# Schedule of the key loads on the SP queue in the attention phase

A Trainium2 kernel in raw Bass, reviewed for correctness before it was run.

## The reference

~~~python
import numpy as np
import jax
import jax.numpy as jnp
def _softmax(x, axis=-1):
    return jax.nn.softmax(x, axis=axis)
def _gelu(x):
    return jax.nn.gelu(x, approximate=True)
def _silu(x):
    return jax.nn.silu(x)
def _sigmoid(x):
    return jax.nn.sigmoid(x)
def _layernorm(x, axis=-1, eps=1e-05):
    m = jnp.mean(x, axis=axis, keepdims=True)
    v = jnp.var(x, axis=axis, keepdims=True)
    return (x - m) / jnp.sqrt(v + eps)
def _scatter_add(tgt, idx, src, axis=0):
    return tgt.at[idx].add(src)
def _segment_sum(src, seg, n):
    return jax.ops.segment_sum(src, seg, n)
kernel_name = 'mk_decoder_preln_d1_seqx_r2_47a5e5'
def setup_inputs(seed: int=0):
    np.random.seed(seed)
    _w = jnp.asarray
    def _rec_inputs():
        import jax
        import jax.numpy as jnp
        _rk = jax.random.key(seed)
        x = -0.0003929 + 0.9999 * jax.random.normal(jax.random.fold_in(_rk, 1), (8, 224, 512), jnp.float32)
        _lenS = 224 - jax.random.randint(jax.random.fold_in(_rk, 7), (8,), 0, max(1, 224 // 4) + 1, jnp.int32)
        _lenS2 = 750 - jax.random.randint(jax.random.fold_in(_rk, 8), (8,), 0, max(1, 750 // 4) + 1, jnp.int32)
        _ctx_512P = jax.random.normal(jax.random.fold_in(_rk, 11), (8, 16, 256), jnp.float32)
        _ctx_512c = jax.random.dirichlet(jax.random.fold_in(_rk, 511), 0.3 * jnp.ones((16,), jnp.float32), (8, 750))
        _ctx_512t = jnp.einsum('bsk,bkd->bsd', _ctx_512c, _ctx_512P)
        _ctx_512t = _ctx_512t * jax.lax.rsqrt(jnp.mean(jnp.square(_ctx_512t)) + 1e-12) * 0.953939
        ctx_512 = -1.39393e-06 + 0.999914 * (_ctx_512t + 0.3 * jax.random.normal(jax.random.fold_in(_rk, 611), (8, 750, 256), jnp.float32))
        return (x, ctx_512)
    x, ctx_512 = _rec_inputs()
    def _L0_attn_setup():
        import jax, jax.numpy as jnp
        import numpy as np
        D_CONV = 4
        DT_RANK = 64
        D_STATE = 16
        def silu(v):
            return v * jax.nn.sigmoid(v)
        key = jax.random.key(seed)
        ks = jax.random.split(key, 10)
        B, L, d_model, d_inner = (2, 1024, 512, 1024)
        def nrm(k, shape, scale):
            return jax.random.normal(k, shape, dtype=jnp.float32) * scale
        A = jnp.tile(jnp.arange(1, D_STATE + 1, dtype=jnp.float32), (d_inner, 1))
        return {'x': nrm(ks[0], (B, L, d_model), 1.0), 'W_in': nrm(ks[1], (d_model, 2 * d_inner), d_model ** (-0.5)), 'conv_w': nrm(ks[2], (d_inner, D_CONV), D_CONV ** (-0.5)), 'conv_b': nrm(ks[3], (d_inner,), 0.02), 'W_x': nrm(ks[4], (d_inner, DT_RANK + 2 * D_STATE), d_inner ** (-0.5)), 'W_dt': nrm(ks[5], (DT_RANK, d_inner), DT_RANK ** (-0.5)), 'b_dt': nrm(ks[6], (d_inner,), 0.02), 'A_log': jnp.log(A), 'D': jnp.ones((d_inner,), dtype=jnp.float32), 'W_out': nrm(ks[7], (d_inner, d_model), d_inner ** (-0.5))}
    _L0_attn_all = _L0_attn_setup()
    _L0_attn_in = {k: v for k, v in _L0_attn_all.items() if k in ('W_in', 'conv_w', 'conv_b', 'W_x', 'W_dt', 'b_dt', 'A_log', 'D', 'W_out')}
    del _L0_attn_all
    def _L0_xattn_setup():
        import jax, jax.numpy as jnp
        import numpy as np
        HEADS = 16
        D_MODEL = 512
        IMG_MODEL = 256
        D_K = D_MODEL // HEADS
        key = jax.random.key(seed)
        ks = jax.random.split(key, 12)
        B, LQ, LKV = (8, 1024, 512)
        s_dm = 1.0 / np.sqrt(D_MODEL)
        s_im = 1.0 / np.sqrt(IMG_MODEL)
        return {'q': jax.random.normal(ks[0], (B, LQ, D_MODEL), jnp.float32), 'k': jax.random.normal(ks[1], (B, LKV, IMG_MODEL), jnp.float32), 'v': jax.random.normal(ks[2], (B, LKV, IMG_MODEL), jnp.float32), 'Wq': jax.random.normal(ks[3], (D_MODEL, D_MODEL), jnp.float32) * s_dm, 'bq': jnp.zeros((D_MODEL,), jnp.float32), 'Wk': jax.random.normal(ks[4], (IMG_MODEL, D_MODEL), jnp.float32) * s_im, 'bk': jnp.zeros((D_MODEL,), jnp.float32), 'Wv': jax.random.normal(ks[5], (IMG_MODEL, D_MODEL), jnp.float32) * s_im, 'bv': jnp.zeros((D_MODEL,), jnp.float32), 'Wo': jax.random.normal(ks[6], (D_MODEL, D_MODEL), jnp.float32) * s_dm, 'bo': jnp.zeros((D_MODEL,), jnp.float32)}
    _L0_xattn_all = _L0_xattn_setup()
    _L0_xattn_in = {k: v for k, v in _L0_xattn_all.items() if k in ('Wq', 'bq', 'Wk', 'bk', 'Wv', 'bv', 'Wo', 'bo')}
    del _L0_xattn_all
    def _L0_ffn_setup():
        import jax, jax.numpy as jnp
        import numpy as np
        key = jax.random.key(seed)
        ks = jax.random.split(key, 6)
        B, L, D, E = (4, 1024, 512, 4)
        H = 4 * D
        x = jax.random.normal(ks[0], (B, L, D), dtype=jnp.float32)
        rW1 = jax.random.normal(ks[1], (D, 2 * D), dtype=jnp.float32) * (2.0 / D) ** 0.5
        rb1 = jnp.zeros((2 * D,), dtype=jnp.float32)
        rW2 = jax.random.normal(ks[2], (2 * D, E), dtype=jnp.float32) * (2.0 / (2 * D)) ** 0.5
        rb2 = jnp.zeros((E,), dtype=jnp.float32)
        We1 = jax.random.normal(ks[3], (E, D, H), dtype=jnp.float32) * (2.0 / D) ** 0.5
        be1 = jnp.zeros((E, H), dtype=jnp.float32)
        We2 = jax.random.normal(ks[4], (E, H, D), dtype=jnp.float32) * (2.0 / H) ** 0.5
        be2 = jnp.zeros((E, D), dtype=jnp.float32)
        return {'x': x, 'rW1': rW1, 'rb1': rb1, 'rW2': rW2, 'rb2': rb2, 'We1': We1, 'be1': be1, 'We2': We2, 'be2': be2}
    _L0_ffn_all = _L0_ffn_setup()
    _L0_ffn_in = {k: v for k, v in _L0_ffn_all.items() if k in ('rW1', 'rb1', 'rW2', 'rb2', 'We1', 'be1', 'We2', 'be2')}
    del _L0_ffn_all
    return {'x': x, 'ctx_512': ctx_512, 'L0_attn_W_in': _L0_attn_in['W_in'], 'L0_attn_conv_w': _L0_attn_in['conv_w'], 'L0_attn_conv_b': _L0_attn_in['conv_b'], 'L0_attn_W_x': _L0_attn_in['W_x'], 'L0_attn_W_dt': _L0_attn_in['W_dt'], 'L0_attn_b_dt': _L0_attn_in['b_dt'], 'L0_attn_A_log': _L0_attn_in['A_log'], 'L0_attn_D': _L0_attn_in['D'], 'L0_attn_W_out': _L0_attn_in['W_out'], 'L0_xattn_Wq': _L0_xattn_in['Wq'], 'L0_xattn_bq': _L0_xattn_in['bq'], 'L0_xattn_Wk': _L0_xattn_in['Wk'], 'L0_xattn_bk': _L0_xattn_in['bk'], 'L0_xattn_Wv': _L0_xattn_in['Wv'], 'L0_xattn_bv': _L0_xattn_in['bv'], 'L0_xattn_Wo': _L0_xattn_in['Wo'], 'L0_xattn_bo': _L0_xattn_in['bo'], 'L0_ffn_rW1': _L0_ffn_in['rW1'], 'L0_ffn_rb1': _L0_ffn_in['rb1'], 'L0_ffn_rW2': _L0_ffn_in['rW2'], 'L0_ffn_rb2': _L0_ffn_in['rb2'], 'L0_ffn_We1': _L0_ffn_in['We1'], 'L0_ffn_be1': _L0_ffn_in['be1'], 'L0_ffn_We2': _L0_ffn_in['We2'], 'L0_ffn_be2': _L0_ffn_in['be2']}
def reference(x, ctx_512, L0_attn_W_in, L0_attn_conv_w, L0_attn_conv_b, L0_attn_W_x, L0_attn_W_dt, L0_attn_b_dt, L0_attn_A_log, L0_attn_D, L0_attn_W_out, L0_xattn_Wq, L0_xattn_bq, L0_xattn_Wk, L0_xattn_bk, L0_xattn_Wv, L0_xattn_bv, L0_xattn_Wo, L0_xattn_bo, L0_ffn_rW1, L0_ffn_rb1, L0_ffn_rW2, L0_ffn_rb2, L0_ffn_We1, L0_ffn_be1, L0_ffn_We2, L0_ffn_be2):
    import jax
    import jax.numpy as jnp
    def _L0_attn_ref(x, W_in, conv_w, conv_b, W_x, W_dt, b_dt, A_log, D, W_out):
        import jax, jax.numpy as jnp
        import numpy as np
        D_CONV = 4
        DT_RANK = 64
        D_STATE = 16
        def silu(v):
            return v * jax.nn.sigmoid(v)
        B, L, _ = x.shape
        d_inner = W_dt.shape[1]
        xz = x @ W_in
        xb, z = jnp.split(xz, 2, axis=-1)
        xp = jnp.pad(xb, ((0, 0), (D_CONV - 1, 0), (0, 0)))
        xc = sum((xp[:, k:k + L, :] * conv_w[:, k] for k in range(D_CONV))) + conv_b
        xb = silu(xc)
        x_dbl = xb @ W_x
        dt_low, Bm, Cm = jnp.split(x_dbl, [DT_RANK, DT_RANK + D_STATE], axis=-1)
        dt = jax.nn.softplus(dt_low @ W_dt + b_dt)
        A = -jnp.exp(A_log)
        def step(h, inp):
            dt_t, B_t, C_t, x_t = inp
            dA = jnp.exp(A * dt_t[..., None])
            h = h * dA + (x_t * dt_t)[..., None] * B_t[:, None, :]
            y = jnp.einsum('bdn,bn->bd', h, C_t)
            return (h, y)
        xs = (dt.swapaxes(0, 1), Bm.swapaxes(0, 1), Cm.swapaxes(0, 1), xb.swapaxes(0, 1))
        h0 = jnp.zeros((B, d_inner, D_STATE), dtype=x.dtype)
        _, ys = jax.lax.scan(step, h0, xs)
        y = ys.swapaxes(0, 1) + xb * D
        out = y * silu(z)
        return out @ W_out
    def _L0_xattn_ref(q, k, v, Wq, bq, Wk, bk, Wv, bv, Wo, bo):
        import jax, jax.numpy as jnp
        import numpy as np
        HEADS = 16
        D_MODEL = 512
        IMG_MODEL = 256
        D_K = D_MODEL // HEADS
        B, LQ, _ = q.shape
        LKV = k.shape[1]
        qh = (q @ Wq + bq).reshape(B, LQ, HEADS, D_K).transpose(0, 2, 1, 3)
        kh = (k @ Wk + bk).reshape(B, LKV, HEADS, D_K).transpose(0, 2, 1, 3)
        vh = (v @ Wv + bv).reshape(B, LKV, HEADS, D_K).transpose(0, 2, 1, 3)
        scale = 1.0 / np.sqrt(D_K)
        scores = jnp.einsum('bhqd,bhkd->bhqk', qh, kh) * scale
        attn = jax.nn.softmax(scores, axis=-1)
        out = jnp.einsum('bhqk,bhkd->bhqd', attn, vh)
        concat = out.transpose(0, 2, 1, 3).reshape(B, LQ, D_MODEL)
        return concat @ Wo + bo
    def _L0_ffn_ref(x, rW1, rb1, rW2, rb2, We1, be1, We2, be2):
        import jax, jax.numpy as jnp
        import numpy as np
        E = We1.shape[0]
        top_k = min(2, E)
        rh = jax.nn.gelu(x @ rW1 + rb1, approximate=False)
        router_logits = rh @ rW2 + rb2
        router_probs = jax.nn.softmax(router_logits, axis=-1)
        expert_weights, expert_indices = jax.lax.top_k(router_probs, top_k)
        one_hot = jax.nn.one_hot(expert_indices, E, dtype=x.dtype)
        token_mask = one_hot.sum(axis=2)
        combine_w = (one_hot * expert_weights[..., None]).sum(axis=2)
        out = jnp.zeros_like(x)
        for e in range(E):
            xi = x * token_mask[..., e:e + 1]
            h = jax.nn.gelu(xi @ We1[e] + be1[e], approximate=False)
            yo = h @ We2[e] + be2[e]
            out = out + yo * combine_w[..., e:e + 1]
        return out
    x = x + _L0_attn_ref(_layernorm(x, axis=-1), L0_attn_W_in, L0_attn_conv_w, L0_attn_conv_b, L0_attn_W_x, L0_attn_W_dt, L0_attn_b_dt, L0_attn_A_log, L0_attn_D, L0_attn_W_out)
    x = x + _L0_xattn_ref(_layernorm(x, axis=-1), ctx_512, ctx_512, L0_xattn_Wq, L0_xattn_bq, L0_xattn_Wk, L0_xattn_bk, L0_xattn_Wv, L0_xattn_bv, L0_xattn_Wo, L0_xattn_bo)
    x = x + _L0_ffn_ref(_layernorm(x, axis=-1), L0_ffn_rW1, L0_ffn_rb1, L0_ffn_rW2, L0_ffn_rb2, L0_ffn_We1, L0_ffn_be1, L0_ffn_We2, L0_ffn_be2)
    return x
_drawn_inputs = setup_inputs
def setup_inputs(seed=0):
    import zlib
    import numpy as np
    out = dict(_drawn_inputs(seed))
    spreads = {'L0_attn_D': (1.0, 0.2),
     'L0_xattn_bq': (0.0, 0.286),
     'L0_xattn_bk': (0.0, 2.0),
     'L0_xattn_bv': (0.0, 0.1),
     'L0_xattn_bo': (0.0, 0.1),
     'L0_ffn_rb1': (0.0, 0.1),
     'L0_ffn_rb2': (0.0, 0.1),
     'L0_ffn_be1': (0.0, 0.1),
     'L0_ffn_be2': (0.0, 0.1)}
    factors = {'L0_attn_b_dt': 5.519, 'L0_attn_conv_b': 2.842}
    for name, (base, spread) in spreads.items():
        noise = np.random.default_rng([zlib.crc32(name.encode()), seed]).standard_normal(out[name].shape)
        drawn = base * np.exp(spread * noise) if base else spread * noise
        out[name] = jnp.asarray(drawn.astype(out[name].dtype))
    for name, factor in factors.items():
        out[name] = (out[name] * factor).astype(out[name].dtype)
    return out
~~~

## The kernel before

This version failed with a data race:

~~~text
RaceCondition: Single-core race (core 0)
WRITE(t_k3) without proper synchronization with prior op WRITE(t_k3) that updates t_k_loaded1 to 16, but this WRITE only waited on t_k_loaded1 >= 0 since its last clear or decrement (16 increments before that are not counted). Both are SDMA packets (numbered per (queue, engine) ring, over the whole run, in the order their producers registered them): prior is packets on HWDGE queue of SP (qSPDynamicHW) engines 0,1,2,3,4,5,6,7,8,9,10,11,12,13,14,15 (#760 on engine 0); current is packets on HWDGE queue of SP (qSPDynamicHW) engines 0,1,2,3,4,5,6,7,8,9,10,11,12,13,14,15 (#764 on engine 0): same rin [cut]
Prior Instruction I-9225 :  SP DMACopy out=[dt.float32@t_k3_set+3000:[[6000, 32], [750, 4], [1, 750]]] in=[dt.float32@kh_d_set+96000:[[750, 32], [24000, 4], [1, 750]]] queue=qSPDynamicHW mode=Copy oob_is_err=True cce_op=AluOpType.bypass single_packet=False ant_dge_precooked=True  update:S[t_k_loaded1]+=16
Current Instruction I-9231 :  SP DMACopy out=[dt.float32@t_k3_set+3000:[[6000, 32], [750, 4], [1, 750]]] in=[dt.float32@kh_d_set+96000:[[750, 32], [24000, 4], [1, 750]]] queue=qSPDynamicHW mode=Copy oob_is_err=True cce_op=AluOpType.bypass single_packet=False ant_dge_precooked=True  update:S[t_k_loaded1]+=16
~~~

Parts that the change does not touch are left out, as marked.

~~~python
from contextlib import ExitStack
import concourse.bass as bass
from concourse import mybir
F32 = mybir.dt.float32
F32R = mybir.dt.float32r
I32 = mybir.dt.int32
U32 = mybir.dt.uint32
ALU = mybir.AluOpType
ACT = mybir.ActivationFunctionType
AX = mybir.AxisListType
P = 128
EPS = 1e-5
B, L, DM = 8, 224, 512
T = B * L
TT = 112
NT = T // TT
KC = DM // P
DI = 1024
CC = DI // P
TAPS = 4
R, NS = 64, 16
XR = R + 2 * NS
GB = 2
G = B // GB
GL = GB * L
TH = T // 2
TB = T // P
ITEMS = 2 * CC
PAD = 32
NSEG = 4
SEG = L // NSEG
SLOT = SEG + 2
FA = 30
FB = SLOT - FA
ROWS = 32
AT = 18
CTX, CD = 750, 256
CT = 125
NC = CTX // CT
CK = CD // P
HEADS, DK = 16, 32
HALF = CTX // 2
RH = 1024
RC = RH // P
E, H = 4, 2048
HC = H // P
SLOTS = T
GT = 2 * P
EG = SLOTS // GT
XS = (E * SLOTS // 512 + 1) * 512
def mamba_in(nc, x, W_in, conv_w, conv_b, W_x, W_dt, b_dt, ident_in, xb_d, z_d, dt_d, ut_d, bt_d, cs_d, xs_d):
    ctx = ExitStack()
    sems = []
    with ctx:
        def sb(name, shape, dt=F32):
            return ctx.enter_context(nc.sbuf_tensor("a_" + name, shape, dt))
        def sem(name):
            sems.append(nc.alloc_semaphore(name="a_" + name))
# ... lines 59 to 79 left out
        ps = ctx.enter_context(nc.psum_tensor("a_ps", [P, 8, 512], F32))
# ... lines 81 to 104 left out
        N_LOADS = 7
        UT_BANKS = ((6, 0, 4), (7, 4, 7))
# ... lines 107 to 415 left out
def state_space(nc, A_log, D, ident_in, xb_d, z_d, dt_d, ut_d, bt_d, cs_d, y_d, ctxT_in, Wk, bk, Wv, kh_d, kl_d, v_d):
    ctx = ExitStack()
    UNITS = B * CC
    HIGH, LOW = 0, 1
    with ctx:
        def sb(name, shape, dt=F32):
            return ctx.enter_context(nc.sbuf_tensor("s_" + name, shape, dt))
        def sem(name):
            return ctx.enter_context(nc.semaphore("s_" + name))
        ident = sb("ident", [P, P])
        mask = sb("mask", [3 * ROWS, ROWS])
        A = sb("A", [P, CC, NS])
# ... lines 428 to 442 left out
        ub = ctx.enter_context(nc.psum_tensor("s_ub", [P, 2, 1024], F32))
        yps = ctx.enter_context(nc.psum_tensor("s_yps", [P, 2, 512], F32))
        kvps = ctx.enter_context(nc.psum_tensor("s_kvps", [P, 2, 512], F32))
# ... lines 446 to 455 left out
        V_TILES = [(0, 1), (2, 3), (4,), (5,)]
# ... lines 457 to 663 left out
                        nc.vector.tensor_copy(slots(s)[:, :, 1], h[:, u % 2, k - 1, :, SLOT - 1]).then_inc(carry_done, 1)
                        dve.wait_ge(carry_done, (NSEG - 1) * u + k)
                    nc.vector.tensor_tensor_scan(h[:, u % 2, k].rearrange("p n t -> p (n t)"),
                                                 decay[:, u % 2, k].rearrange("p n t -> p (n t)"),
                                                 ub[:, s % 2, AT:AT + NS * SLOT], 0.0, ALU.mult, ALU.add).then_inc(scan_done, 1)
                    if k == 0 and u % 2 == 1:
                        low_keys(u - 1)
                    if k == 2 and u >= 2:
                        outputs(u - 2)
            for u in (UNITS - 2, UNITS - 1):
                outputs(u)
        @block.tensor
        def _(pe):
            def fill(s):
                u, k = s // NSEG, s % NSEG
                b = u // CC
                if u % 2 == 0 and k == 0:
                    pe.wait_ge(ut_loaded[u // 2 % 2], 96 * (u // 4 + 1))
                if u % CC == 0 and k == 0:
                    if b == 0:
                        pe.wait_ge(first_diag, 1)
                    else:
                        pe.wait_ge(diag_done, FA * b)
                if s >= 2:
                    pe.wait_ge(scan_done, s - 1)
                at = slots(s)
                for half, first, end in ((0, 0, 9), (0, 9, NS), (1, 0, 8), (1, 8, NS)):
                    width = FB if half else FA
                    ins = nc.tensor.matmul(at[:, first:end, half * FA:half * FA + width],
                                           ut[:, u // 2 % 2, 2 * k + half, u % 2 * P:u % 2 * P + P],
                                           diag[:, b % 2, 2 * k + half, first:end, 0:width], start=True, stop=True)
                ins.then_inc(fill_done, 1)
            def sums(u, states):
                if states[0] == 0:
                    pe.wait_ge(hc_done, NSEG * (u + 1))
                    if u >= 2:
                        pe.wait_ge(y_done, u - 1)
                for n in states:
                    ins = nc.tensor.matmul(yps[:, u % 2, 0:L], ident[:], hc[:, u % 2, :, n], start=(n == 0), stop=(n == NS - 1))
                if states[-1] == NS - 1:
                    ins.then_inc(sum_done, 1)
            def keys_values(u, pieces):
                b, q = u // CC, u % CC // 2
                if u % CC == 0 and pieces[0] == 0:
                    pe.wait_ge(ctx_loaded[b % 2], 16 * (b // 2 + 1))
                if u % 2 == 0:
                    if pieces[0] == 0 and u >= 1:
                        pe.wait_ge(v_done, NC * b + V_TILES[q][0])
                    for i in pieces:
                        a, k = i // 2, i % 2
                        ins = nc.tensor.matmul(kvps[:, a, 0:HALF], wk[:, k, q * P:(q + 1) * P],
                                               cxT[:, b % 2, k, a * HALF:(a + 1) * HALF], start=(k == 0), stop=(k == CK - 1))
                    if pieces[-1] == 3:
                        ins.then_inc(k_mm, 1)
                else:
                    if pieces[0] == 0:
                        pe.wait_ge(k_split, KC * b + q + 1)
                    for i in pieces:
                        if i // 2 < len(V_TILES[q]):
                            t, k = V_TILES[q][i // 2], i % 2
                            ins = nc.tensor.matmul(kvps[0:CT, t % 2], cxT[:, b % 2, k, t * CT:(t + 1) * CT], wv[:, k],
                                                   start=(k == 0), stop=(k == CK - 1))
                            if k == 1:
                                ins.then_inc(v_mm, 1)
            fill(0)
            fill(1)
            pe.wait_ge(consts, 16 * 5)
            for u in range(UNITS):
                for k in range(NSEG):
                    if k == 0 and u >= 2:
                        sums(u - 2, range(12, NS))
                    if k >= 1 and u >= 1:
                        sums(u - 1, range(4 * k - 4, 4 * k))
                    if k >= 1:
                        keys_values(u, (range(0, 1), range(1, 2), range(2, 4))[k - 1])
                    if NSEG * u + k + 2 < NSEG * UNITS:
                        fill(NSEG * u + k + 2)
            sums(UNITS - 2, range(12, NS))
            sums(UNITS - 1, range(NS))
def attention(nc, x, kh_d, kl_d, v_d, y_d, W_out, Wq, bq, bv, Wo, bo, rW1, rb1, rW2, rb2, ident_in,
              q_d, x2_d, xn_d, logits_d):
    ctx = ExitStack()
    STEPS = B * HEADS
    EVEN = HALF + 1
    LAG, PV_LAG, SUM_LAG = 3, 7, 8
    ROWS3 = 3 * DK
    PT = 6
    PARTS = ((0, kh_d), (1, kl_d), (2, kh_d))
    TURN_BANK, PV_BANK, BANK5, BANK6 = 2, 7, 5, 6
    with ctx:
        def sb(name, shape, dt=F32):
            return ctx.enter_context(nc.sbuf_tensor("t_" + name, shape, dt))
        def sem(name):
            return ctx.enter_context(nc.semaphore("t_" + name))
        ident = sb("ident", [P, P])
        wout, wq = sb("wout", [P, CC, DM]), sb("wq", [P, KC, DM])
        wo, rw1, rw2 = sb("wo", [P, KC, DM]), sb("rw1", [P, KC, RH]), sb("rw2", [P, RC, E])
        bqc, bvc, rb1c = sb("bqc", [P, KC]), sb("bvc", [P, KC]), sb("rb1c", [P, RC])
        bor, rb2r = sb("bor", [P, DM]), sb("rb2r", [P, E])
        onehot = sb("onehot", [ROWS3 + 2, 2])
        ones = sb("ones", [CT, DK])
        gT = sb("gT", [P, CC, L])
        xt = sb("xt", [TT, 2, DM])
        xb = sb("xb", [TT, 2, 2, DM])
        k3 = sb("k3", [ROWS3 + 2, 2, 4, CTX], F32R)
        q3 = sb("q3", [ROWS3 + 2, 2, HEADS, L], F32R)
        v = sb("v", [CT, NC, DM])
        qh, ql = sb("qh", [P, 2, L], F32R), sb("ql", [P, 2, L], F32R)
        xn = [sb("xn1", [TT, 2, DM]), sb("xn2", [TT, 2, DM])]
        xnT = [sb("xnT1", [P, KC, L]), sb("xnT2", [P, KC, L])]
        nmax = sb("nmax", [TT, 2, HEADS])
        pT = sb("pT", [CT, PT, NC, L])
        part = sb("part", [CT, 3, L])
        rsum = sb("rsum", [CT, PT, L])
        rinv, o = sb("rinv", [P, L]), sb("o", [P, L])
        oT = sb("oT", [P, KC, L])
        rh = sb("rh", [P, RC, L])
        lg = sb("lg", [TT, B, 2, E])
        st, mv, rstd = sb("st", [TT, 4, 6]), sb("mv", [TT, 4, 2]), sb("rstd", [TT, 2, 2])
        ps = ctx.enter_context(nc.psum_tensor("t_ps", [P, 8, 512], F32))
        first_loaded, w_loaded, rest_loaded, g_loaded, x_loaded, q_loaded = (
            sem(n) for n in ("first_loaded", "w_loaded", "rest_loaded", "g_loaded", "x_loaded", "q_loaded"))
        k_loaded, q_stored = ([sem(f"{n}{i}") for i in range(2)] for n in ("k_loaded", "q_stored"))
        v_loaded = [sem(f"v_loaded{j}") for j in range(KC)]
        x2_stored, xn_stored, lg_stored = sem("x2_stored"), sem("xn_stored"), sem("lg_stored")
        ones_set, rows_zeroed, rows_set, q_scaled = (sem(n) for n in ("ones_set", "rows_zeroed", "rows_set", "q_scaled"))
        score_mm, max_done, turn_mm, turn_done = (sem(n) for n in ("score_mm", "max_done", "turn_mm", "turn_done"))
        st_mm, exp_done, sum_step, sum_done = (sem(n) for n in ("st_mm", "exp_done", "sum_step", "sum_done"))
        pv_mm, sums_mm, rinv_done, o_read, o_done = (sem(n) for n in ("pv_mm", "sums_mm", "rinv_done", "o_read", "o_done"))
        out_mm, x1_done, x1b_done, wo_mm, x2_done = (sem(n) for n in ("out_mm", "x1_done", "x1b_done", "wo_mm", "x2_done"))
        stat, mv_done, var, std, rstd_done, xn_done, xn_mm, xn_turned = (
            [sem(f"{n}{w}") for w in (1, 2)] for n in ("stat", "mv", "var", "std", "rstd", "xn", "xn_mm", "xn_turned"))
        q_mm, q_high, q_low = sem("q_mm"), sem("q_high"), sem("q_low")
        rh_mm, rh_pre, rh_done, lg_mm, lg_done = (sem(n) for n in ("rh_mm", "rh_pre", "rh_done", "lg_mm", "lg_done"))
        N_W, N_REST = 4, 6
        def among(n, count):
            return 0 <= n < count
        def batches(n):
            return min(max(n, 0), B)
        def steps():
            for it in range(-1, B + 2):
                for sl in range(HEADS):
                    yield it, sl, it * HEADS + sl
        block = ctx.enter_context(nc.Block())
        @block.sync
        def _(sp):
            def rows(w):
                return w.rearrange("(k p) n -> p k n", p=P)
            def load_g(b):
                if b >= 1:
                    sp.wait_ge(out_mm, 2 * b)
                sp.dma_start(gT[:], y_d[:, :, b * L:(b + 1) * L].rearrange("c p t -> p c t")).then_inc(g_loaded, 16)
            def load_x(b):
                if b >= 1:
                    sp.wait_ge(x1b_done, 2 * b)
                    sp.wait_ge(xn_done[0], 2 * b)
                sp.dma_start(xt[:], x[b].rearrange("(u p) d -> p u d", p=TT)).then_inc(x_loaded, 16)
            def load_keys(J):
                if J >= 2:
                    sp.wait_ge(st_mm, 3 * 4 * (J - 1))
                for i, src in PARTS:
                    sp.dma_start(k3[i * DK:(i + 1) * DK, J % 2].bitcast(F32),
                                 src[J // KC, J % KC].rearrange("(r p) t -> p r t", p=DK)).then_inc(k_loaded[J % 2], 16)
            def load_values(J):
                b, j = J // KC, J % KC
                if b >= 1:
                    sp.wait_ge(pv_mm, J - KC + 1)
                sp.dma_start(v[:, :, j * P:(j + 1) * P], v_d[b, :, :, j * P:(j + 1) * P].rearrange("i p d -> p i d")
                             ).then_inc(v_loaded[j], 16)
            def store_queries(b, j):
                sp.wait_ge(q_high, KC * b + j + 1)
                sp.dma_start(q_d[0, b, j], qh[:, j % 2].bitcast(F32)).then_inc(q_stored[j % 2], 16)
                sp.wait_ge(q_low, KC * b + j + 1)
                sp.dma_start(q_d[1, b, j], ql[:, j % 2].bitcast(F32)).then_inc(q_stored[j % 2], 16)
            def load_queries(b):
                for s in q_stored:
                    sp.wait_ge(s, 64 * (b + 1))
                if b >= 2:
                    sp.wait_ge(st_mm, 3 * HEADS * (b - 1))
                for i, src in enumerate((0, 0, 1)):
                    sp.dma_start(q3[i * DK:(i + 1) * DK, b % 2].bitcast(F32),
                                 q_d[src, b].rearrange("j (r p) t -> p (j r) t", p=DK)).then_inc(q_loaded, 16)
            sp.dma_start(ident[:], ident_in).then_inc(first_loaded, 16)
            load_g(0)
            sp.dma_start(wout[:], rows(W_out)).then_inc(first_loaded, 16)
            load_x(0)
            sp.dma_start(onehot[ROWS3:ROWS3 + 2], ident_in[0:2, 0:2]).then_inc(w_loaded, 16)
            for dst, src in ((bqc[:], bq), (bvc[:], bv), (wq[:], rows(Wq))):
                sp.dma_start(dst, src).then_inc(w_loaded, 16)
            load_keys(0)
            load_g(1)
            for dst, src in ((bor[:], bo.partition_broadcast(P)), (wo[:], rows(Wo)), (rb1c[:], rb1), (rw1[:], rows(rW1)),
                             (rw2[:], rows(rW2)), (rb2r[:], rb2.partition_broadcast(P))):
                sp.dma_start(dst, src).then_inc(rest_loaded, 16)
            for j in range(KC):
                load_values(j)
            for it, sl, s in steps():
                a, c = it + 1, it - 1
                if sl % 4 == 0 and s >= SUM_LAG and among((s - SUM_LAG) // 4 + KC, B * KC):
                    load_values((s - SUM_LAG) // 4 + KC)
                if sl % 4 == 2 and among((s + 2) // 4, B * KC) and s >= 2:
                    load_keys((s + 2) // 4)
                if sl == 4 and it >= 0 and among(a + 1, B):
                    load_g(a + 1)
                if sl == 8 and among(c, B):
                    sp.wait_ge(x2_done, 2 * c + 2)
                    sp.dma_start(x2_d[c], xb[:, c % 2]).then_inc(x2_stored, 16)
                    sp.wait_ge(xn_done[1], 2 * c + 2)
                    sp.dma_start(xn_d[c], xn[1][:]).then_inc(xn_stored, 16)
                if 9 <= sl < 9 + KC and among(a, B):
                    store_queries(a, sl - 9)
                if sl == 13 and among(a, B):
                    load_queries(a)
                    if a == 0:
                        load_keys(1)
                    if a + 1 < B:
                        load_x(a + 1)
            sp.wait_ge(lg_done, 2 * B)
            sp.dma_start(logits_d.rearrange("b p u e -> p b u e"), lg[:]).then_inc(lg_stored, 16)
            sp.wait_ge(lg_stored, 16)
            sp.wait_ge(x2_stored, 16 * B)
            sp.wait_ge(xn_stored, 16 * B)
        @block.gpsimd
        def _(pool):
            nc.gpsimd.memset(ones[:], 1.0).then_inc(ones_set, 1)
            def row_sum(g):
                pool.wait_ge(exp_done, 3 * g + 3)
                p = pT[:, g % PT]
                nc.gpsimd.tensor_tensor(part[:], p[:, 0:3], p[:, 3:6], ALU.add).then_inc(sum_step, 1)
                pool.wait_ge(sum_step, 2 * g + 1)
                nc.gpsimd.tensor_tensor(part[:, 0], part[:, 0], part[:, 1], ALU.add).then_inc(sum_step, 1)
                pool.wait_ge(sum_step, 2 * g + 2)
                if g >= PT:
                    pool.wait_ge(sums_mm, (g - PT) // 4 + 1)
                nc.gpsimd.tensor_tensor(rsum[:, g % PT], part[:, 0], part[:, 2], ALU.add).then_inc(sum_done, 1)
            def with_bias(b):
                if b == 0:
                    pool.wait_ge(rest_loaded, 16 * N_REST)
                pool.wait_ge(x1_done, 2 * b + 2)
                if b >= 2:
                    pool.wait_ge(x2_stored, 16 * (b - 1))
                    pool.wait_ge(xn_done[1], 2 * (b - 1))
                for u in range(2):
                    nc.gpsimd.tensor_tensor(xb[:, b % 2, u], xt[:, u], bor[0:TT], ALU.add).then_inc(x1b_done, 1)
            for it, sl, s in steps():
                if sl == 10 and among(it + 1, B):
                    with_bias(it + 1)
                if among(s - LAG, STEPS):
                    row_sum(s - LAG)
        @block.vector
        def _(dve):
            def negative_max(s, u):
                n = 2 * s + u
                dve.wait_ge(score_mm, n + 1)
                h = s % HEADS
                nc.vector.tensor_reduce(nmax[:, u, h:h + 1], ps[0:TT, 0:2, 0:EVEN], AX.XY, ALU.max, negate=True).then_inc(max_done, 1)
            def residual1(b, u):
                dve.wait_ge(x_loaded, 16 * (b + 1))
                dve.wait_ge(out_mm, 2 * b + u + 1)
                nc.vector.tensor_tensor(xt[:, u], ps[0:TT, (BANK5, BANK6)[u]], xt[:, u], ALU.add).then_inc(x1_done, 1)
            def residual2(b, u):
                dve.wait_ge(x1b_done, 2 * b + u + 1)
                dve.wait_ge(wo_mm, 2 * b + u + 1)
                nc.vector.tensor_tensor(xb[:, b % 2, u], ps[0:TT, (BANK6, BANK5)[u]], xb[:, b % 2, u], ALU.add).then_inc(x2_done, 1)
            def statistics(b, w):
                rows, ready = (xt, x1_done) if w == 0 else (xb[:, b % 2], x2_done)
                for u in range(2):
                    dve.wait_ge(ready, 2 * b + u + 1)
                    nc.vector.bn_stats(st[:, 2 * w + u], rows[:, u]).then_inc(stat[w], 1)
                for u in range(2):
                    dve.wait_ge(stat[w], 2 * b + u + 1)
                    nc.vector.bn_aggr(mv[:, 2 * w + u], st[:, 2 * w + u]).then_inc(mv_done[w], 1)
                dve.wait_ge(mv_done[w], 2 * b + 2)
                nc.vector.tensor_scalar(rstd[:, w], mv[:, 2 * w:2 * w + 2, 1], EPS, None, ALU.add).then_inc(var[w], 1)
            def normalise(b, w):
                rows = xt if w == 0 else xb[:, b % 2]
                dve.wait_ge(std[w], b + 1)
                nc.vector.reciprocal(rstd[:, w], rstd[:, w]).then_inc(rstd_done[w], 1)
                dve.wait_ge(rstd_done[w], b + 1)
                if b >= 1:
                    dve.wait_ge(xn_mm[w], 2 * b)
                    if w == 1:
                        dve.wait_ge(xn_stored, 16 * b)
                for u in range(2):
                    nc.vector.tensor_scalar(xn[w][:, u], rows[:, u], mv[:, 2 * w + u, 0:1], rstd[:, w, u:u + 1],
                                            ALU.subtract, ALU.mult).then_inc(xn_done[w], 1)
            def low_queries(b, j):
                n = KC * b + j
                dve.wait_ge(q_high, n + 1)
                if n >= 2:
                    dve.wait_ge(q_stored[j % 2], 32 * (n // 2))
                nc.vector.scalar_tensor_tensor(out=ql[:, j % 2], in0=ps[:, BANK6, 0:L], scalar=bqc[:, j:j + 1],
                                               in1=qh[:, j % 2].bitcast(F32), op0=ALU.add, op1=ALU.subtract).then_inc(q_low, 1)
            def hidden(b, q, bank):
                if q == 0 and b >= 1:
                    dve.wait_ge(lg_mm, 2 * b)
                dve.wait_ge(rh_mm, RC * b + q + 1)
                nc.vector.tensor_scalar(rh[:, q], ps[:, bank, 0:L], rb1c[:, q:q + 1], None, ALU.add).then_inc(rh_pre, 1)
            def logits(b):
                dve.wait_ge(lg_mm, 2 * b + 2)
                for u in range(2):
                    nc.vector.tensor_tensor(lg[:, b, u], ps[0:TT, BANK5, u * E:(u + 1) * E], rb2r[0:TT], ALU.add).then_inc(lg_done, 1)
            def outputs(J):
                b, j = J // KC, J % KC
                dve.wait_ge(sums_mm, J + 1)
                nc.vector.reciprocal(rinv[:], ps[:, PV_BANK, L:2 * L]).then_inc(rinv_done, 1)
                dve.wait_ge(rinv_done, J + 1)
                nc.vector.tensor_tensor(o[:], ps[:, PV_BANK, 0:L], rinv[:], ALU.mult).then_inc(o_read, 1)
                dve.wait_ge(o_read, J + 1)
                if j == 0 and b >= 1:
                    dve.wait_ge(wo_mm, 2 * b)
                nc.vector.tensor_scalar(oT[:, j], o[:], bvc[:, j:j + 1], None, ALU.add).then_inc(o_done, 1)
            nc.vector.memset(k3[ROWS3:ROWS3 + 2].bitcast(F32), 0.0).then_inc(rows_zeroed, 1)
            dve.wait_ge(rows_zeroed, 1)
            dve.wait_ge(w_loaded, 16 * N_W)
            for r in range(4):
                nc.vector.tensor_scalar(k3[ROWS3:ROWS3 + 2, :, r], k3[ROWS3:ROWS3 + 2, :, r].bitcast(F32),
                                        onehot[ROWS3:ROWS3 + 2, r % 2:r % 2 + 1], None, ALU.add).then_inc(rows_set, 1)
            for it, sl, s in steps():
                a, c, last = it + 1, it - 1, it - 2
                if it == 0 and sl == 0:
                    dve.wait_ge(rest_loaded, 16 * N_REST)
                if among(s, STEPS):
                    negative_max(s, 0)
                if among(a, B):
                    if sl in (1, 3):
                        residual1(a, sl // 2)
                    if sl == 4:
                        statistics(a, 0)
                    if sl == 7:
                        normalise(a, 0)
                    if 9 <= sl < 9 + KC:
                        low_queries(a, sl - 9)
                if sl == 4 and among(last, B):
                    logits(last)
                if among(c, B):
                    if sl in (5, 6):
                        residual2(c, sl - 5)
                    if sl == 6:
                        statistics(c, 1)
                    if sl == 7:
                        normalise(c, 1)
                    if sl in (13, 14, 15):
                        hidden(c, {13: 4, 14: 6, 15: 7}[sl], BANK6)
                if among(s, STEPS):
                    negative_max(s, 1)
                if (s - SUM_LAG) % 4 == 0 and among((s - SUM_LAG) // 4, B * KC):
                    outputs((s - SUM_LAG) // 4)
                if among(c, B) and 9 <= sl < 14:
                    hidden(c, {9: 0, 10: 1, 11: 2, 12: 3, 13: 5}[sl], BANK5)
        @block.scalar
        def _(act):
            def exponentials(g):
                if g >= PT:
                    act.wait_ge(pv_mm, (g - PT) // 4 + 1)
                    act.wait_ge(sum_done, g - PT + 1)
                for i in range(3):
                    act.wait_ge(st_mm, 3 * g + i + 1)
                    nc.scalar.activation(pT[:, g % PT, 2 * i:2 * i + 2], ps[0:CT, TURN_BANK + i, 0:2 * L].rearrange("p (i t) -> p i t", i=2),
                                         ACT.Exp).then_inc(exp_done, 1)
            def turned_max(p):
                act.wait_ge(turn_mm, p + 1)
                b, h = 2 * p // HEADS, 2 * p % HEADS
                nc.scalar.activation(q3[ROWS3:ROWS3 + 2, b % 2, h:h + 2], ps[0:2, TURN_BANK, 0:L].unsqueeze(1).to_broadcast([2, 2, L]),
                                     ACT.Copy).then_inc(turn_done, 1)
            def deviation(b, w):
                act.wait_ge(var[w], b + 1)
                nc.scalar.activation(rstd[:, w], rstd[:, w], ACT.Sqrt).then_inc(std[w], 1)
            def turned_norm(b, w, u):
                act.wait_ge(xn_mm[w], 2 * b + u + 1)
                nc.scalar.activation(xnT[w][:, :, u * TT:(u + 1) * TT],
                                     ps[:, (BANK6, BANK5)[u], 0:KC * TT].rearrange("p (k t) -> p k t", k=KC),
                                     ACT.Copy).then_inc(xn_turned[w], 1)
            def high_queries(b, j):
                n = KC * b + j
                act.wait_ge(q_mm, n + 1)
                if n >= 2:
                    act.wait_ge(q_stored[j % 2], 32 * (n // 2))
                    act.wait_ge(q_low, n - 1)
                nc.scalar.activation(qh[:, j % 2], ps[:, BANK6, 0:L], ACT.Identity, bias=bqc[:, j:j + 1]).then_inc(q_high, 1)
            def gelu(b):
                act.wait_ge(rh_pre, RC * (b + 1))
                nc.scalar.activation(rh[:], rh[:], ACT.Gelu).then_inc(rh_done, 1)
            act.wait_ge(w_loaded, 16 * N_W)
            for t in (wq, bqc):
                nc.scalar.activation(t[:], t[:], ACT.Copy, scale=float(DK) ** -0.5).then_inc(q_scaled, 1)
            act.wait_ge(q_scaled, 2)
            for it, sl, s in steps():
                a, c, last = it + 1, it - 1, it - 2
                if among(s - LAG, STEPS):
                    exponentials(s - LAG)
                if sl == 0 and among(last, B):
                    gelu(last)
                if sl == 7:
                    if among(a, B):
                        deviation(a, 0)
                    if among(c, B):
                        deviation(c, 1)
                if sl == 8:
                    for w, b in ((0, a), (1, c)):
                        if among(b, B):
# ... lines 1065 to 1233 left out
def experts(nc, We1, be1, We2, be2, upper_in, ident_in, tile_starts_in, x2_d, xn_d, logits_d, xs_d, out):
    ctx = ExitStack()
    PAIRS = [(a, b) for a in range(E) for b in range(a + 1, E)]
    WG = 4
    CW = HC // WG
    GW = CW * P
    RING = 4
    AHEAD = 2
    HALVES = GT // P
    with ctx:
        def sb(name, shape, dt=F32):
            return ctx.enter_context(nc.sbuf_tensor("e_" + name, shape, dt))
        def sem(name):
            return ctx.enter_context(nc.semaphore("e_" + name))
# ... lines 1248 to 1270 left out
        ps = ctx.enter_context(nc.psum_tensor("e_ps", [P, 8, 512], F32))
        H_BANK, Y_BANK, X_BANK = 0, 4, 6
        xn = [part[0:TT, g].bitcast(F32) for part, g in ((w1l, 2), (w1l, 3), (w2l, 2), (w2l, 3))]
        back = [w1h[0:TT].bitcast(F32), w1l[0:TT].bitcast(F32)]
        S = {n: sem(n) for n in (
# ... lines 1276 to 1281 left out
        FIRST = {n: 1 + HC for n in ("h_mm", "h_done", "h_high", "h_split", "l2_mm")}
# ... lines 1283 to 1288 left out
        N_CONST = 3
# ... lines 1290 to 1311 left out
        STEPS_TO_MASK = 5 + len(PAIRS) + E * (len(PAIRS) * 2 // E + 1)
# ... lines 1313 to 1395 left out
        def _(dve):
# ... lines 1397 to 1431 left out
            FAR = float(E * SLOTS)
# ... lines 1433 to 1570 left out
def decoder(nc, a, out):
    def scratch(name, shape):
        return nc.dram_tensor(name, shape, F32, kind="Internal").ap()
# ... lines 1574 to 1589 left out
_INS = ["x", "ctx_512"] + ["L0_attn_" + n for n in ("W_in", "conv_w", "conv_b", "W_x", "W_dt", "b_dt", "A_log", "D", "W_out")] \
    + ["L0_xattn_" + n for n in ("Wq", "bq", "Wk", "bk", "Wv", "bv", "Wo", "bo")] \
    + ["L0_ffn_" + n for n in ("rW1", "rb1", "rW2", "rb2", "We1", "be1", "We2", "be2")]
_COLUMNS = ["L0_attn_conv_b", "L0_attn_b_dt", "L0_attn_D", "L0_xattn_bq", "L0_xattn_bk", "L0_xattn_bv", "L0_ffn_rb1", "L0_ffn_be1"]
def kernel(**inputs):
# ... lines 1595 to 1606 left out
    a = {name: nc.dram_tensor("in_" + name, v.shape, F32, kind="ExternalInput").ap() for name, v in arrays.items()}
    out = nc.dram_tensor("out", (B, L, DM), F32, kind="ExternalOutput").ap()
# ... lines 1609 to 1612 left out
~~~

## The change

The attention phase streams keys in groups of four heads into the two slots of `k3`. Groups 0 and 1 are fetched ahead of the main steps, group 1 directly after the first batch's queries. Every later group is fetched two steps before its first score, once the previous occupant of its slot has been consumed. The edit makes the periodic load start at group 2, so each group is loaded exactly once.

~~~diff
--- before.py
+++ after.py
@@ -860,9 +860,9 @@
             for it, sl, s in steps():
                 a, c = it + 1, it - 1
                 if sl % 4 == 0 and s >= SUM_LAG and among((s - SUM_LAG) // 4 + KC, B * KC):
                     load_values((s - SUM_LAG) // 4 + KC)
-                if sl % 4 == 2 and among((s + 2) // 4, B * KC) and s >= 2:
+                if sl % 4 == 2 and among((s + 2) // 4, B * KC) and s >= 6:
                     load_keys((s + 2) // 4)
                 if sl == 4 and it >= 0 and among(a + 1, B):
                     load_g(a + 1)
                 if sl == 8 and among(c, B):
~~~

## The check

The check is the build for the chip, then a run in the instruction-level simulator with its race detector on. The run must end, and the outputs must be finite and agree with the reference within bounds. The ways it can end:

A. it passes
B. a data race: two accesses to the same memory (SBUF, PSUM or DRAM) that nothing orders, a PSUM bank conflict among them
C. a semaphore race: a wait that different increments can meet, or an increment or clear that is not ordered with a wait and can change what the wait sees
D. deadlock or hang: instructions wait on each other for ever, whether the build finds the cycle, the simulator stops, or the run times out
E. NaN or inf turns up in an output or on the way
F. wrong values: finite, but they differ from the reference by more than the check allows
G. a read of memory that was never written or still holds another tile's data, or an access out of bounds
H. the build refuses the kernel: no space, an operand or instruction that the hardware rules do not allow, or a check of the builder such as low-precision accumulation
I. the chip stops the program with an error

## The review, before the run

**What failed before.** Group 1 was loaded twice. The first load was the `if a == 0: load_keys(1)` branch at it=-1, sl=13. The second came from the periodic line at s=2, where (2+2)//4 = 1. For J=1 `load_keys` has no wait, so two sets of DMAs wrote `k3[:, 1]` unordered. Sharing the SP queue does not help: the Trainium skill's page "DMA: Bandwidth & Descriptors" says one queue does not order the writes of two DMAs. A wait on the completion semaphore does.

**Coverage after the change.** The periodic line fires at sl%4==2 with s>=6:
- s=6 gives J=2, s=10 gives J=3, s=14 gives J=4, and so on to s=122 with J=31.
- J=0 is loaded before the loop and J=1 at it=-1.
- All 32 groups are loaded once. s=-2 and s=2 are both excluded.

**`k_loaded` counts.** Each load adds 3 × 16 = 48 to `k_loaded[J % 2]`. A single load per group gives the natural target 48·(J//2+1). With the double load, slot 1 would have run 48 ahead. The PE wait itself is in the omitted lines.

**Reuse of `k3` slots.**
- `load_keys(J)` waits `st_mm >= 3 * 4 * (J - 1)`. With three increments per step, this means every step up to 4J-5, the last of group J-2, has run its transposed scores.
- PE must have waited for group J-2's load before those matmuls. That orders old write, reads and new write, and it also keeps the two loads' semaphore increments apart.
- The plain score matmuls of the same group come earlier in the PE stream.
- Rows 96 and 97 are written only by DVE, and the DMAs touch rows 0 to 95.

**Deadlock on SP.**
- At s=6, `load_keys(2)` needs `st_mm` = 12, so step 3 must be finished. `exponentials(s - LAG)` uses LAG=3, so step 3 belongs to s=6. By then PE may need group 1 for scores 4 to 6, and that load was issued at it=-1.
- At s=10, `load_keys(3)` needs step 7 and group 2, already issued at s=6. In general step 4J-5 falls at s=4J-2, the step that issues the load.
- Query stores sit behind these waits. The store of query chunk n=5 (it=0, sl=10) follows `load_keys(3)`. Its first dependent is `high_queries` with n=7 at sl=12, which needs `q_stored[1]` ≥ 96. PE's step 7 at s=10 does not depend on that.
- `load_values(J)` at s=4J'+8 needs `pv_mm` = J'+1, with PV_LAG=7 one step earlier.

**Other SP traffic, found consistent.**
- `load_g`: batches 0 and 1 are loaded before the loop and 2 to 7 at sl=4. Each is gated by `out_mm >= 2b`.
- `load_x(b)`: gated by both readers of `xt`, through `x1b_done` and `xn_done[0]`.
- `load_queries(b)`: needs 64·(b+1) on each `q_stored`, which is two chunks × two stores × 16 per batch. Slot reuse is covered by 48·(b-1) on `st_mm`.
- `xb` reuse: `with_bias` waits `x2_stored` 16·(b-1) and `xn_done[1]` 2·(b-1). The next store cannot fill that count early. DVE reaches it only after row sums that Pool issues later than `with_bias`.
- `pT` and `rsum`: six slots, gated by `pv_mm` and `sum_done`, and by `sums_mm`. For g=6 the value is 1, available at PE steps 7 and 8.

**Shapes and numerics.** No access pattern, dtype or arithmetic changes. The preceding version built and simulated as far as the second group-1 load. The first two phases and the attention prologue had therefore run without complaint, including the transitive ordering of `load_g(1)` and `load_x(1)`. The duplicate carried the same bytes, so removing it loses no data.

**Least trusted place.** The omitted PE program of `attention` deserves the least trust: its `k_loaded` targets and its handovers of banks 2, 5 and 6. The failing run stopped near s=2, so the steady state and the experts phase were not exercised there. Nothing visible conflicts with them, and the edit itself is complete.

Chances: A 0.74, B 0.08, C 0.03, D 0.05, E 0.01, F 0.05, G 0.02, H 0.01, I 0.01.

Forecast: A

## The result

The version failed with a data race.

~~~text
RaceCondition: Single-core race (core 0)
WRITE(t_part) without proper synchronization with prior op READ(t_part) which is Pool instruction #356, but this WRITE is only synchronized with Pool instructions through #355.
Prior Instruction I-9639 :  PL TensorTensor wait:S[t_sum_step]>=2 out=[dt.float32@t_rsum_set:[[1344, 125], [1, 224]]] in=[dt.float32@t_part_set:[[672, 125], [1, 224]], dt.float32@t_part_set+448:[[672, 125], [1, 224]]] op=AluOpType.add  update:S[t_sum_done]++1
Current Instruction I-9641 :  PL TensorTensor wait:S[t_exp_done]>=6 out=[dt.float32@t_part_set:[[672, 125], [1, 672]]] in=[dt.float32@t_pT_set+1344:[[8064, 125], [1, 672]], dt.float32@t_pT_set+2016:[[8064, 125], [1, 672]]] op=AluOpType.add  update:S[t_sum_step]++1
~~~

## The repair

A later version passed the same check. Against the failing version:

~~~diff
--- before.py
+++ after.py
@@ -882,18 +882,20 @@
             sp.dma_start(logits_d.rearrange("b p u e -> p b u e"), lg[:]).then_inc(lg_stored, 16)
             sp.wait_ge(lg_stored, 16)
             sp.wait_ge(x2_stored, 16 * B)
             sp.wait_ge(xn_stored, 16 * B)
         @block.gpsimd
         def _(pool):
             nc.gpsimd.memset(ones[:], 1.0).then_inc(ones_set, 1)
             def row_sum(g):
                 pool.wait_ge(exp_done, 3 * g + 3)
+                if g >= 1:
+                    pool.wait_ge(sum_done, g)
                 p = pT[:, g % PT]
                 nc.gpsimd.tensor_tensor(part[:], p[:, 0:3], p[:, 3:6], ALU.add).then_inc(sum_step, 1)
                 pool.wait_ge(sum_step, 2 * g + 1)
                 nc.gpsimd.tensor_tensor(part[:, 0], part[:, 0], part[:, 1], ALU.add).then_inc(sum_step, 1)
                 pool.wait_ge(sum_step, 2 * g + 2)
                 if g >= PT:
                     pool.wait_ge(sums_mm, (g - PT) // 4 + 1)
                 nc.gpsimd.tensor_tensor(rsum[:, g % PT], part[:, 0], part[:, 2], ALU.add).then_inc(sum_done, 1)
             def with_bias(b):
~~~

## Why

**The fault.** It lies in `row_sum` on the Pool engine, in lines the change did not touch. `part` is one buffer with no slot index: `part = sb("part", [CT, 3, L])`. Every call of `row_sum` uses it for three adds:
- The first add overwrites all of it: `nc.gpsimd.tensor_tensor(part[:], p[:, 0:3], p[:, 3:6], ALU.add).then_inc(sum_step, 1)`.
- The second adds `part[:, 1]` into `part[:, 0]` and raises `sum_step` again.
- The third reads `part[:, 0]` and `part[:, 2]` into `rsum` and raises `sum_done`.

Inside one call, the waits on `sum_step` at 2g+1 and 2g+2 order the adds. Between calls nothing orders the third add before the next call's first. The next call's first add waits only for `pool.wait_ge(exp_done, 3 * g + 3)`, which Scalar raises after writing `pT`. The third add raises only `sum_done`, and the Pool program never waits on it.

**Matching the message.**
- The prior op is the third add of `row_sum(0)`. It waits for `t_sum_step` >= 2, which is 2·0+2. It reads `t_part_set` at offsets 0 and 448 (0 and 2·224) and writes `t_rsum_set` at offset 0, which is slot 0.
- The current op is the first add of `row_sum(1)`. It waits for `t_exp_done` >= 6, which is 3·1+3. It reads `pT` from offset 1344 (6·224, slot 1) and writes all 672 elements of `part`.
- "only synchronized with Pool instructions through #355" is the second add of `row_sum(0)`. The last Pool completion waited for was `sum_step` >= 2, which that add supplies. Nothing waited for #356.

With LAG = 3, these calls fall at s=3 and s=4. Pool issues nothing between them, since `with_bias` runs only at sl=10. This is the first pair of calls at which the hazard can occur, and no wait in the printed code covers any later pair. From g=6 on, `exponentials` waits for `sum_done` at g-5, but that vouches for calls up to `row_sum(g-6)`, not for `row_sum(g-1)`.

**The change under review.** It removed the doubled load of key group 1, and the new run no longer reports `t_k3`. The `row_sum` code was the same in the version before, so the hazard was already there. The earlier run reported the key race instead.

**The repair.** It consists of two lines placed before the first add: `if g >= 1:` and `pool.wait_ge(sum_done, g)`. `sum_done` rises by one per call, so the value g means the third adds of calls 0 to g-1 have completed. That includes the read of `part` in `row_sum(g-1)`. The overwrite is then ordered after the read in every trip.

This is a real ordering through completion, not a silencing of the check. It adds no cycle: the third add of `row_sum(g-1)` precedes the new wait in Pool order, and the wait needs nothing issued later. Both added lines belong to the cure, and the rest of the hunk is context. The later version keeps `s >= 6`.

**Not settled.** No run shows whether the simulator would have produced wrong values, because the detector reported first. Giving `part` a second slot instead was not run.

## On a chip

Harm on a chip is doubtful and was not run. The Trainium skill's page "GPSIMD Engine Reference" says each Q7 core keeps the same 16 partitions in every instruction and starts the next once its own share is finished. Both adds use the same 125 partitions of `part`, so each core would overwrite only what it has already read; the stale read measured there concerns partitions that a different core wrote.

## The review in hindsight

The review missed the fault and gave B only 0.08. The gap is at the step "`pT` and `rsum`: six slots, gated by `pv_mm` and `sum_done`, and by `sums_mm`." Nothing in the run contradicts that sentence, but it stops short: it checked the input and the output of `row_sum` and passed over `part`, the scratch buffer between them. That the Pool queue keeps successive uses of `part` apart was left unexamined.

The printed code was enough to find it. The declaration `part = sb("part", [CT, 3, L])` has no slot dimension. The whole gpsimd block is shown, and it waits on `sum_step` between adds of one call but nowhere on `sum_done`. Asking which wait lets `row_sum(1)` overwrite what the last add of `row_sum(0)` reads would have found none.

The review did note that the earlier run stopped near s=2, so the steady state had not been exercised. It then placed least trust in the omitted PE program rather than walking the Pool program in view. Its analysis of the key loads was not contradicted by the run.

## What to carry to other kernels

For each scratch buffer without a slot index, find the wait that orders the next trip's first write after this trip's last read, even when both run on one engine. Waits between the steps of one trip do not cover the step from the last back to the first: check that the engine that reuses the buffer has a wait, or on the same engine an explicit drain, that shows the last step complete. When a change removes the first race a tool reported, code beyond that point is unproven, so review the unchanged loops as if they were new.
